# A change to a kernel

A Trainium2 kernel in raw Bass. Each change is traced through the code before it is run; then its result is given, and at the end why.

## The inputs

From the reference program:

~~~python
kernel_name = 'mk_adaln_ffn_d1_seqx_r8_fed4b7'
~~~

The reference program's inputs, by name, type and shape:

~~~text
x: float32 [32, 32, 512]
itok_B_2_6: int32 [32]
L0_cond_W_gate: float32 [1376, 512]
L0_cond_W_up: float32 [1376, 512]
L0_cond_W_down: float32 [512, 1376]
L0_cond_A_gate: float32 [1, 16, 16, 512]
L0_cond_B_gate: float32 [1, 16, 1376, 16]
L0_cond_A_up: float32 [1, 16, 16, 512]
L0_cond_B_up: float32 [1, 16, 1376, 16]
L0_cond_A_down: float32 [1, 16, 16, 1376]
L0_cond_B_down: float32 [1, 16, 512, 16]
L0_ffn_router_weight: float32 [64, 512]
L0_ffn_router_bias: float32 [64]
L0_ffn_expert_bias: float32 [64, 512]
~~~

## The kernel

This version passes the check below. Parts that the changes do not touch are left out, as marked.

~~~python
from contextlib import ExitStack
import concourse.bass as bass
from concourse import mybir
F32 = mybir.dt.float32
F32R = mybir.dt.float32r
I32 = mybir.dt.int32
ALU = mybir.AluOpType
ACT = mybir.ActivationFunctionType
AX_X = mybir.AxisListType.X
P = 128
SEQ = 32
RANK = 16
ADAPTERS = 16
H = 512
F = 1376
E = 64
BATCH = 32
TOKENS = BATCH * SEQ
HC = H // P
FC = -(-F // P)
ROWS = P // RANK
GT = ROWS * SEQ
BT = 512
BLOCKS = TOKENS // BT
assert BLOCKS == 2
GB = BT // GT
BB = BT // SEQ
GROUPS = BLOCKS * GB
TC = BT // P
MATS = 2
GU = MATS * P
A_GU = MATS * HC * RANK
# ... lines 33 to 41 stand in the diff
        self.blk = blk
        self.known = first if pair is None else None
        self.j = first + run
        self.n = blk * FC + first + run
        self.slot = (blk * FC + first) % 2
        self.fills = (blk * FC + first) // 2 + 1 + (0 if pair is None else pair)
        self.first, self.pair = first, pair
    def shift(self, by):
        if self.known is not None and self.known + by >= FC:
            return Step(self.blk + 1, self.known + by - FC)
# ... lines 52 to 58 stand in the diff
        body(Step(blk, head, pair))
        body(Step(blk, head + 1, pair))
    for j in range(FC - tail, FC):
        body(Step(blk, j))
T_ORDER = [(0, 0), (0, 1)]
for _b in range(BLOCKS):
    T_ORDER += [(_b + 1, 0), (_b, 2), (_b + 1, 1)] if _b + 1 < BLOCKS else [(_b, 2)]
def t_count(blk, m):
    return T_ORDER.index((blk, m)) + 1
def build(nc, x_t, adapter, adapter_rows, lane, masks, w_in, a_tab, b_tab, b_down_tab, router_t, router_bias,
          expert_bias, out_t):
    ctx = ExitStack()
    with ctx:
        def sb(name, shape, dt=F32):
            return ctx.enter_context(nc.sbuf_tensor(name, shape, dt))
        def bank(name):
            return ctx.enter_context(nc.psum_tensor(name, [P, 512], F32))
        def sem(name):
            return ctx.enter_context(nc.semaphore(name))
        x_raw = sb("x_raw", [P, HC, BT])
        w_raw = [sb(f"w_raw{s}", [P, HC * GU + H]) for s in range(2)]
        b_raw = [sb(f"b_raw{s}", [P, GB, GU]) for s in range(2)]
        bd_raw = sb("bd_raw", [P, GB, H])
        a_raw = sb("a_raw", [P, BATCH, A_ROW])
        x_s = [[sb(f"x_{k}{b}", [P, HC, BT], F32R) for k in ("hi", "lo")] for b in range(BLOCKS)]
        w_s = [[sb(f"w_{k}{s}", [P, HC * GU + H], F32R) for k in ("hi", "lo")] for s in range(2)]
        b_s = [[sb(f"b_{k}{s}", [P, GB, GU], F32R) for k in ("hi", "lo")] for s in range(2)]
        ad_s = [[sb(f"ad_{k}{s}", [P, BB * RANK], F32R) for k in ("hi", "lo")] for s in range(2)]
        bd_s = [sb(f"bd_{k}", [P, GB, H], F32R) for k in ("hi", "lo")]
        agu_s = [sb(f"agu_{k}", [P, MATS * HC, BB * RANK], F32R) for k in ("hi", "lo")]
        t_s = [[sb(f"t{m}_{k}", [P, BT], F32R) for k in ("hi", "lo")] for m in range(3)]
        act_s = [[sb(f"act_{k}{s}", [P, BT], F32R) for k in ("hi", "lo")] for s in range(2)]
        t_f = sb("t_f", [P, BT])
        silu = sb("silu", [P, BT])
        act_f = sb("act_f", [P, BT])
        down = sb("down", [P, HC, BT])
# ... lines 95 to 114 stand in the diff
        idx_base = sb("idx_base", [P, GROUPS], I32)
        two_chunks = sb("two_chunks", [P, GB], I32)
        idx = [sb(f"idx{s}", [P, GB], I32) for s in range(2)]
        gate_ps = bank("gate_ps")
        up_ps = bank("up_ps")
# ... lines 120 to 127 stand in the diff
        a_loaded = [sem(f"a_loaded{b}") for b in range(BLOCKS)]
        adapter_loaded = sem("adapter_loaded")
        rows_loaded = sem("rows_loaded")
        mask_loaded = sem("mask_loaded")
        small_loaded = sem("small_loaded")
# ... lines 133 to 136 left out
        ones_ready = sem("ones_ready")
        x_hi = sem("x_hi")
        x_lo = sem("x_lo")
        agu_hi = sem("agu_hi")
        agu_lo = sem("agu_lo")
        gu_hi = sem("gu_hi")
        gu_lo = sem("gu_lo")
# ... lines 144 to 146 left out
        bd_lo = sem("bd_lo")
        t_masked = sem("t_masked")
        t_hi = sem("t_hi")
        t_lo = sem("t_lo")
        t_done = sem("t_done")
# ... lines 152 to 157 stand in the diff
        act_lo = sem("act_lo")
        block_done = sem("block_done")
        down_v = sem("down_v")
        down_a = sem("down_a")
        logits_done = sem("logits_done")
        router_step = sem("router_step")
# ... lines 164 to 170 stand in the diff
        scaled_p = sem("scaled_p")
        added_v = sem("added_v")
        added_p = sem("added_p")
        mix_done = sem("mix_done")
        mixed = sem("mixed")
        stored = sem("stored")
        def raw(tile):
            return tile.bitcast(F32)
        block = ctx.enter_context(nc.Block())
# ... lines 180 to 230 stand in the diff
            pool.wait_ge(step_ready, 1)
            pool.wait_ge(idx_ready, 2)
            def gather_b(st):
                if st.reuses():
                    pool.wait_ge(gu_lo, st.n - 1)
                at = idx[st.slot]
                if st.known is not None and st.known < 2:
                    nc.gpsimd.tensor_scalar(at[:, :], idx_base[:, st.blk * GB:(st.blk + 1) * GB], st.known * ADAPTERS * RANK,
                                            None, ALU.add).then_inc(idx_step, 1)
                else:
                    nc.gpsimd.tensor_tensor(at[:, :], at[:, :], two_chunks[:, :], ALU.add).then_inc(idx_step, 1)
                pool.wait_ge(idx_step, st.n + 1)
                pool.sem_inc(idx_taken, 1)
# ... lines 244 to 289 stand in the diff
                act_copy(w_s[s][0][:, 0:HC * GU], w_raw[s][:, 0:HC * GU])
                act.wait_ge(b_loaded[s], 16 * GB * st.fills)
# ... lines 292 to 297 stand in the diff
                act_copy(ad_s[s][0][:, :].rearrange("p (b r) -> p b r", r=RANK), a_down_of(st.blk, st.j)).then_inc(d_hi, 1)
            def t_head(blk, m):
                act.wait_ge(t_masked, t_count(blk, m))
                act_copy(t_s[m][0][:, :], t_f[:, :]).then_inc(t_hi, 1)
# ... lines 302 to 370 stand in the diff
                dve.wait_ge(d_hi, st.n + 1)
                sub(w_s[s][1][:, HC * GU:], w_raw[s][:, HC * GU:], w_s[s][0][:, HC * GU:])
                view = [t[:, :].rearrange("p (b r) -> p b r", r=RANK) for t in ad_s[s]]
                sub(view[1], a_down_of(st.blk, st.j), view[0]).then_inc(d_lo, 1)
            def t_split(src, blk, m):
                if t_count(blk, m) > 1:
                    dve.wait_ge(t_lo, t_count(blk, m) - 1)
                for g in range(GB):
                    cols = slice(g * GT, (g + 1) * GT)
                    last = nc.vector.tensor_tensor(t_f[:, cols], src[:, cols], block_diag, ALU.mult)
# ... lines 381 to 431 stand in the diff
            dve.wait_ge(t_done, 1)
# ... lines 433 to 480 stand in the diff
                pe.matmul(out, w[0], x[0], start=start, stop=False, skip_group_check=True)
                pe.matmul(out, w[0], x[1], start=False, stop=False, skip_group_check=True)
                return pe.matmul(out, w[1], x[0], start=False, stop=stop, skip_group_check=True)
            def both(pair, *at):
                return [t[at] for t in pair]
# ... lines 486 to 496 stand in the diff
                        last = three(aux_ps[:, g * GT:(g + 1) * GT],
                                     both(agu_s, ALLP, m * HC + c, slice(g * P, (g + 1) * P)),
# ... lines 499 to 524 stand in the diff
                pe.wait_ge(act_lo, st.n + 1)
                first = st.known == 0
# ... lines 527 to 539 stand in the diff
                pe.wait_ge(t_lo, t_count(blk, 2))
                for h in range(HC):
                    for g in range(GB):
# ... lines 543 to 588 stand in the diff
                down_step(Step(blk, FC - 1))
# ... lines 590 to 600 stand in the diff
    from concourse import mybir as mb
    from concourse.bass_utils import run_bass_kernel_spmd
    pre = "L0_cond_"
    get = {k: np.ascontiguousarray(v) for k, v in inputs.items()}
    pad = FC * P
# ... lines 606 to 609 left out
    x_t = get["x"].reshape(TOKENS, H).T.reshape(HC, P, TOKENS).transpose(1, 0, 2)
# ... lines 611 to 613 left out
    w_in = np.concatenate([gu, wd], axis=2)
# ... lines 615 to 618 left out
    a_tab = np.concatenate([a_gu, a_down], axis=2)
    b_gu = np.stack([hidden_major(get[pre + k][0].transpose(0, 2, 1), pad).reshape(ADAPTERS * RANK, FC, P)
                     for k in ("B_gate", "B_up")], axis=2)
    b_tab = b_gu.transpose(1, 0, 2, 3).reshape(FC * ADAPTERS * RANK, GU)
    b_down = get[pre + "B_down"][0].transpose(0, 2, 1).reshape(ADAPTERS * RANK, H)
    adapter = get["itok_B_2_6"].reshape(1, BATCH)
    adapter_rows = np.repeat(adapter[0], RANK).reshape(GROUPS, P).T
    lane = (np.arange(P) % RANK).astype(np.int32).reshape(P, 1)
# ... lines 627 to 633 stand in the diff
    arrays = {k: np.ascontiguousarray(v) for k, v in arrays.items()}
    nc = bacc.Bacc("TRN2", target_bir_lowering=False, num_devices=1)
    args = {k: nc.dram_tensor(k, v.shape, mb.dt.from_np(v.dtype), kind="ExternalInput").ap() for k, v in arrays.items()}
    out = nc.dram_tensor("out_t", (P, HC, TOKENS), mb.dt.float32, kind="ExternalOutput").ap()
    build(nc, out_t=out, **args)
    got = run_bass_kernel_spmd(nc, [arrays], core_ids=[0]).results[0]["out_t"]
    return got.transpose(2, 1, 0).reshape(BATCH, SEQ, H)
~~~

## The check

Each version is built for the chip and then run in the instruction-level simulator with its race detector on. The run must end, and the outputs must be finite and agree with the reference within bounds. A version can fail by a data race, a semaphore race, a deadlock, NaN or inf, wrong values, a read of memory that it has not written, or a refusal by the build. The simulator fills memory that was never written with NaN and refuses most reads of bytes that still belong to an earlier tile.

## Change 1, to the kernel above

~~~diff
--- before.py
+++ after.py
@@ -33,9 +33,11 @@
 A_ROW = A_GU + FC * RANK
 ALL = BLOCKS * FC
 LORA_SCALE = 0.5
-HEAD = 3
-TAIL = 2
-RS = 7
+HEAD = (3, 5)
+TAIL = (0, 2)
+RS = 6
+A_POOL = 6
+LOWEST = -3.4028235e38
 class Step:
     def __init__(self, blk, first, pair=None):
         run = 0 if pair is None else 2 * pair
@@ -52,7 +54,8 @@
         return Step(self.blk, self.first + by, self.pair)
     def reuses(self):
         return self.known is None or self.n >= 2
-def steps(eng, blk, body, head=HEAD, tail=TAIL):
+def steps(eng, blk, body, tail=None):
+    head, tail = HEAD[blk], TAIL[blk] if tail is None else tail
     for j in range(head):
         body(Step(blk, j))
     with eng.Fori(0, (FC - head - tail) // 2, 1) as pair:
@@ -95,20 +98,24 @@
         logits = sb("logits", [P, TC, E])
         probs = sb("probs", [P, TC, E])
         rest = sb("rest", [P, TC, E])
+        keep = sb("keep", [P, TC, E])
         weights = sb("weights", [P, TC, E])
-        row_max = sb("row_max", [P, TC])
         row_sum = sb("row_sum", [P, TC])
         row_inv = sb("row_inv", [P, TC])
         top8 = sb("top8", [P, TC, 8])
-        w_t = sb("w_t", [E, BT])
+        w_t = sb("w_t", [2 * E, BT], F32R)
         wsum = sb("wsum", [P, BT])
         mask = sb("mask", [P, GT + P])
         block_diag = mask[:, 0:GT]
         ident = mask[:, GT:GT + P]
-        ones = sb("ones", [E, P])
+        ident_r = sb("ident_r", [P, P], F32R)
+        ones = sb("ones", [2 * E, P], F32R)
         wr = sb("wr", [P, HC, E])
-        rbias = sb("rbias", [P, E])
-        ebias = sb("ebias", [E, H])
+        ones_row = sb("ones_row", [1, P])
+        rbias = sb("rbias", [1, TC * E])
+        ebias = sb("ebias", [2 * E, H])
+        ebias_hi = sb("ebias_hi", [2 * E, H], F32R)
+        ebias_lo = sb("ebias_lo", [E, H], F32R)
         lane_sb = sb("lane_sb", [P, 1], I32)
         rows_sb = sb("rows_sb", [P, GROUPS], I32)
         adapter_sb = sb("adapter_sb", [1, BATCH], I32)
@@ -120,8 +127,16 @@
         down_ps = [bank(f"down_ps{h}") for h in range(HC)]
         td_ps = bank("td_ps")
         aux_ps = bank("aux_ps")
+        x_first = sem("x_first")
+        gu_early = [sem(f"gu_early{s}") for s in range(2)]
+        early_hi = sem("early_hi")
+        early_lo = sem("early_lo")
+        a_loaded_p = sem("a_loaded_p")
+        ident_ready = sem("ident_ready")
+        ebias_hi_done = sem("ebias_hi_done")
+        ebias_lo_done = sem("ebias_lo_done")
         x_loaded = [sem(f"x_loaded{b}") for b in range(BLOCKS)]
-        x_again = [sem(f"x_again{b}") for b in range(BLOCKS)]
+        x_again = sem("x_again")
         w_loaded = [sem(f"w_loaded{s}") for s in range(2)]
         b_loaded = [sem(f"b_loaded{s}") for s in range(2)]
         bd_loaded = sem("bd_loaded")
@@ -152,6 +167,7 @@
         gate_done = sem("gate_done")
         up_done = sem("up_done")
         down_done = sem("down_done")
+        td_done = sem("td_done")
         silu_done = sem("silu_done")
         mul_done = sem("mul_done")
         act_hi = sem("act_hi")
@@ -164,7 +180,8 @@
         exp_done = sem("exp_done")
         weights_done = sem("weights_done")
         wt_done = sem("wt_done")
-        wt_copied = sem("wt_copied")
+        wt_hi = sem("wt_hi")
+        wt_lo = sem("wt_lo")
         wsum_done = sem("wsum_done")
         wsum_copied = sem("wsum_copied")
         scaled_v = sem("scaled_v")
@@ -180,51 +197,52 @@
         @block.sync
         def _(sp):
             sp.dma_start(adapter_sb[:, :], adapter).then_inc(adapter_loaded, 16)
-            sp.dma_start(rows_sb[:, :], adapter_rows).then_inc(rows_loaded, 16)
-            sp.dma_start(lane_sb[:, :], lane).then_inc(rows_loaded, 16)
-            sp.dma_start(x_raw[:, :, :], x_t[:, :, 0:BT]).then_inc(x_loaded[0], 16)
+            sp.dma_start(x_raw[:, 0:1, :], x_t[:, 0:1, 0:BT]).then_inc(x_first, 16)
+            def w_row(j):
+                return w_in[bass.ds(j, 1), :, :].rearrange("a p n -> (a p) n")
             def load_w(st):
                 if st.reuses():
                     sp.wait_ge(d_lo, st.n - 1)
-                sp.dma_start(w_raw[st.slot][:, :], w_in[bass.ds(st.j, 1), :, :].rearrange("a p n -> (a p) n")).then_inc(w_loaded[st.slot], 16)
-            def load_a(blk, b):
-                which = sp.value_load(adapter_sb[0:1, bass.ds(b, 1)], min_val=0, max_val=ADAPTERS - 1)
-                sp.dma_start(a_raw[:, bass.ds(b, 1), :].rearrange("p b n -> p (b n)"),
-                             a_tab[bass.ds(which, 1), :, :].rearrange("a p n -> (a p) n")).then_inc(a_loaded[blk], 16)
-            load_w(Step(0, 0))
-            load_w(Step(0, 1))
+                sp.dma_start(w_raw[st.slot][:, :], w_row(st.j)).then_inc(w_loaded[st.slot], 16)
+            def load_a(start, count, loaded):
+                which = [sp.value_load(adapter_sb[0:1, bass.ds(start + k, 1)], min_val=0, max_val=ADAPTERS - 1)
+                         for k in range(count)]
+                for k in range(count):
+                    sp.dma_start(a_raw[:, bass.ds(start + k, 1), :].rearrange("p b n -> p (b n)"),
+                                 a_tab[bass.ds(which[k], 1), :, :].rearrange("a p n -> (a p) n")).then_inc(loaded, 16)
+            sp.dma_start(w_raw[0][:, 0:HC * GU], w_in[0, :, 0:HC * GU]).then_inc(gu_early[0], 16)
+            sp.dma_start(rows_sb[:, :], adapter_rows).then_inc(rows_loaded, 16)
+            sp.dma_start(lane_sb[:, :], lane).then_inc(rows_loaded, 16)
+            sp.dma_start(x_raw[:, 1:, :], x_t[:, 1:, 0:BT]).then_inc(x_loaded[0], 16)
+            sp.dma_start(w_raw[1][:, 0:HC * GU], w_in[1, :, 0:HC * GU]).then_inc(gu_early[1], 16)
+            sp.wait_ge(adapter_loaded, 16)
+            with sp.Fori(0, 2, 1) as part:
+                load_a((BB - A_POOL) // 2 * part, (BB - A_POOL) // 2, a_loaded[0])
             sp.dma_start(mask[:, :], masks).then_inc(mask_loaded, 16)
-            sp.wait_ge(adapter_loaded, 16)
-            with sp.Fori(0, BB, 1) as b:
-                load_a(0, b)
-            for dst, src in ((wr[:, :, :], router_t), (rbias[:, :], router_bias), (ebias[:, :], expert_bias)):
+            for s in range(2):
+                sp.dma_start(w_raw[s][:, HC * GU:], w_in[s, :, HC * GU:]).then_inc(w_loaded[s], 16)
+            load_w(Step(0, 2))
+            for dst, src in ((wr[:, :, :], router_t), (rbias[:, :], router_bias), (ebias[0:E, :], expert_bias),
+                             (ebias[E:2 * E, :], expert_bias)):
                 sp.dma_start(dst, src).then_inc(small_loaded, 16)
             sp.wait_ge(x_lo, 1)
             sp.dma_start(x_raw[:, :, :], x_t[:, :, BT:2 * BT]).then_inc(x_loaded[1], 16)
-            load_w(Step(0, 2))
-            with sp.Fori(BB, BATCH, 1) as b:
-                load_a(1, b)
             with sp.Fori(0, (FC - 3) // 2, 1) as pair:
                 load_w(Step(0, 3, pair))
                 load_w(Step(0, 4, pair))
+                load_a(BB + 4 * pair, 4, a_loaded[1])
             load_w(Step(1, 0))
             sp.wait_ge(x_lo, 2)
-            sp.dma_start(x_raw[:, :, :], x_t[:, :, 0:BT]).then_inc(x_again[0], 16)
+            sp.dma_start(x_raw[:, :, :], x_t[:, :, 0:BT]).then_inc(x_again, 16)
             with sp.Fori(0, (FC - 1) // 2, 1) as pair:
                 load_w(Step(1, 1, pair))
                 load_w(Step(1, 2, pair))
             for blk in range(BLOCKS):
+                result = down if blk == BLOCKS - 1 else x_raw
                 for h in range(HC):
                     sp.wait_ge(mixed, blk * HC + h + 1)
-                    sp.dma_start(out_t[:, h:h + 1, blk * BT:(blk + 1) * BT], x_raw[:, h:h + 1, :]).then_inc(stored, 16)
-                if blk == 0:
-                    sp.wait_ge(stored, HC * 16)
-                    sp.dma_start(x_raw[:, :, :], x_t[:, :, BT:2 * BT]).then_inc(x_again[1], 16)
+                    sp.dma_start(out_t[:, h:h + 1, blk * BT:(blk + 1) * BT], result[:, h:h + 1, :]).then_inc(stored, 16)
             sp.wait_ge(stored, BLOCKS * HC * 16)
-        def residual(tt, blk, h, sem_scaled, sem_added, wait, count):
-            tt(down[:, h, :], down[:, h, :], wsum[:, :], ALU.mult).then_inc(sem_scaled, 1)
-            wait(sem_scaled, count)
-            tt(x_raw[:, h, :], x_raw[:, h, :], down[:, h, :], ALU.add).then_inc(sem_added, 1)
         @block.gpsimd
         def _(pool):
             nc.gpsimd.memset(two_chunks[:, :], 2 * ADAPTERS * RANK).then_inc(step_ready, 1)
@@ -244,46 +262,72 @@
                 for g in range(GB):
                     pool.indirect_dma_start(b_raw[st.slot][:, g, :], None, b_tab[:, :],
                                             bass.IndirectOffsetOnAxis(ap=at[:, g:g + 1], axis=0)).then_inc(b_loaded[st.slot], 16)
-            def sum_residual(blk):
-                pool.wait_ge(wsum_copied, blk + 1)
-                pool.wait_ge(down_a, 2 * blk + 2)
-                pool.wait_ge(x_again[blk], 16)
-                for h in (2, 3):
-                    residual(nc.gpsimd.tensor_tensor, blk, h, scaled_p, added_p, pool.wait_ge, 2 * blk + h - 1)
+            def load_a(start, count):
+                which = [pool.value_load(adapter_sb[0:1, bass.ds(start + k, 1)], min_val=0, max_val=ADAPTERS - 1)
+                         for k in range(count)]
+                for k in range(count):
+                    pool.dma_start(a_raw[:, bass.ds(start + k, 1), :].rearrange("p b n -> p (b n)"),
+                                   a_tab[bass.ds(which[k], 1), :, :].rearrange("a p n -> (a p) n")).then_inc(a_loaded_p, 16)
+            def scale_rows(blk, h):
+                nc.gpsimd.tensor_tensor(down[:, h, :], down[:, h, :], wsum[:, :], ALU.mult).then_inc(scaled_p, 1)
+            def body(st):
+                if st.n == 1 and st.known is not None:
+                    pool.wait_ge(adapter_loaded, 16)
+                    with pool.Fori(0, 2, 1) as part:
+                        load_a(BB - A_POOL + A_POOL // 2 * part, A_POOL // 2)
+                gather_b(st)
+                if st.known == 1:
+                    if st.blk:
+                        pool.wait_ge(bd_lo, st.blk)
+                    for g in range(GB):
+                        col = st.blk * GB + g
+                        pool.indirect_dma_start(bd_raw[:, g, :], None, b_down_tab[:, :],
+                                                bass.IndirectOffsetOnAxis(ap=idx_base[:, col:col + 1], axis=0)).then_inc(bd_loaded, 16)
+                if st.blk and st.known == 4:
+                    pool.wait_ge(wsum_copied, st.blk)
+                    pool.wait_ge(down_a, 2 * st.blk)
+                    pool.wait_ge(down_v, 2 * st.blk)
+                    pool.wait_ge(x_again, 16)
+                    for h in range(HC):
+                        scale_rows(st.blk - 1, h)
+                        pool.wait_ge(scaled_p, h + 1)
+                        nc.gpsimd.tensor_tensor(x_raw[:, h, :], x_raw[:, h, :], down[:, h, :], ALU.add).then_inc(added_p, 1)
             for blk in range(BLOCKS):
-                def body(st):
-                    gather_b(st)
-                    if st.known == 1:
-                        if st.blk:
-                            pool.wait_ge(bd_lo, st.blk)
-                        for g in range(GB):
-                            col = st.blk * GB + g
-                            pool.indirect_dma_start(bd_raw[:, g, :], None, b_down_tab[:, :],
-                                                    bass.IndirectOffsetOnAxis(ap=idx_base[:, col:col + 1], axis=0)).then_inc(bd_loaded, 16)
-                    if st.blk and st.known == 4:
-                        sum_residual(st.blk - 1)
-                steps(pool, blk, body, head=5)
-            sum_residual(BLOCKS - 1)
+                steps(pool, blk, body, tail=0)
+            pool.wait_ge(wsum_copied, BLOCKS)
+            pool.wait_ge(down_a, 2 * BLOCKS)
+            pool.wait_ge(down_v, 2 * BLOCKS)
+            for h in (2, 3):
+                scale_rows(BLOCKS - 1, h)
         def act_copy(dst, src):
             return nc.scalar.activation(dst, src, ACT.Copy)
         def a_down_of(blk, j):
             return a_raw[:, blk * BB:(blk + 1) * BB, bass.ds(A_GU + j * RANK, RANK)]
-        def a_gu_of(blk, k):
-            return a_raw[:, blk * BB:(blk + 1) * BB, k * RANK:(k + 1) * RANK]
+        def a_gu_of(blk, m):
+            at = a_raw[:, blk * BB:(blk + 1) * BB, m * HC * RANK:(m + 1) * HC * RANK]
+            return at.rearrange("p b (c r) -> p c b r", r=RANK)
+        def agu_at(k, m):
+            return agu_s[k][:, m * HC:(m + 1) * HC, :].rearrange("p c (b r) -> p c b r", r=RANK)
+        def gate_bank(st):
+            return down_ps[2] if st.known == 1 and st.blk == 0 else gate_ps
+        def up_bank(st):
+            return down_ps[3] if st.known == 1 and st.blk == 0 else up_ps
         @block.scalar
         def _(act):
-            def split_x(blk):
-                act.wait_ge(x_loaded[blk], 16)
-                act_copy(x_s[blk][0][:, :, :], x_raw[:, :, :]).then_inc(x_hi, 1)
             def split_agu(blk):
-                act.wait_ge(a_loaded[blk], 16 * BB)
+                act.wait_ge(a_loaded[blk], 16 * (BB if blk else BB - A_POOL))
                 if blk:
                     act.wait_ge(t_done, 2 * blk)
-                for k in range(MATS * HC):
-                    last = act_copy(agu_s[0][:, k, :].rearrange("p (b r) -> p b r", r=RANK), a_gu_of(blk, k))
-                last.then_inc(agu_hi, 1)
+                if not blk:
+                    act.wait_ge(a_loaded_p, 16 * A_POOL)
+                for m in range(MATS):
+                    act_copy(agu_at(0, m), a_gu_of(blk, m)).then_inc(agu_hi, 1)
             def split_gu(st):
                 s, n = st.slot, st.n
+                if not st.reuses():
+                    act.wait_ge(b_loaded[s], 16 * GB)
+                    act_copy(b_s[s][0][:, :, :], b_raw[s][:, :, :]).then_inc(gu_hi, 1)
+                    return
                 act.wait_ge(w_loaded[s], 16 * st.fills)
                 if st.reuses():
                     act.wait_ge(up_done, n - 1)
@@ -292,6 +336,7 @@
                 act_copy(b_s[s][0][:, :, :], b_raw[s][:, :, :]).then_inc(gu_hi, 1)
             def split_d(st):
                 s, n = st.slot, st.n
+                act.wait_ge(w_loaded[s], 16 * st.fills)
                 if st.reuses():
                     act.wait_ge(down_done, n - 1)
                 act_copy(w_s[s][0][:, HC * GU:], w_raw[s][:, HC * GU:])
@@ -302,69 +347,80 @@
             def router_exp(blk):
                 act.wait_ge(router_step, RS * blk + 3)
                 nc.scalar.activation(probs[:, :, :], logits[:, :, :], ACT.Exp).then_inc(exp_done, 1)
-            def copy_wt(blk):
+            def head_wt(blk):
                 act.wait_ge(wt_done, blk + 1)
-                act_copy(w_t[:, :], aux_ps[0:E, :]).then_inc(wt_copied, 1)
+                act_copy(w_t[0:E, :], aux_ps[0:E, :]).then_inc(wt_hi, 1)
             def copy_wsum(blk):
                 act.wait_ge(wsum_done, blk + 1)
-                act_copy(wsum[:, :], aux_ps[:, :]).then_inc(wsum_copied, 1)
-            split_x(0)
+                act_copy(wsum[:, :], (aux_ps if blk < BLOCKS - 1 else td_ps)[:, :]).then_inc(wsum_copied, 1)
+            act.wait_ge(x_first, 16)
+            for c in range(HC):
+                if c == 1:
+                    act.wait_ge(x_loaded[0], 16)
+                act_copy(x_s[0][0][:, c, :], x_raw[:, c, :])
+                if c == 0:
+                    act.wait_ge(gu_early[0], 16)
+                act_copy(w_s[0][0][:, c * GU:(c + 1) * GU], w_raw[0][:, c * GU:(c + 1) * GU]).then_inc(early_hi, 1)
+            act.wait_ge(gu_early[1], 16)
+            act_copy(w_s[1][0][:, 0:HC * GU], w_raw[1][:, 0:HC * GU]).then_inc(early_hi, 1)
             split_gu(Step(0, 0))
             split_agu(0)
             t_head(0, 0)
             t_head(0, 1)
+            split_gu(Step(0, 1))
             for blk in range(BLOCKS):
                 def body(st):
+                    if st.blk and st.known == 2:
+                        copy_wsum(st.blk - 1)
                     split_d(st)
-                    if not (st.blk == BLOCKS - 1 and st.known == FC - 1):
+                    if not (st.known == FC - 1 or st.known == 0 and not st.blk):
                         split_gu(st.shift(1))
                     act.wait_ge(gate_done, st.n + 1)
-                    nc.scalar.activation(silu[:, :], gate_ps[:, :], ACT.Silu).then_inc(silu_done, 1)
+                    nc.scalar.activation(silu[:, :], gate_bank(st)[:, :], ACT.Silu).then_inc(silu_done, 1)
                     act.wait_ge(mul_done, st.n + 1)
                     act_copy(act_s[st.slot][0][:, :], act_f[:, :]).then_inc(act_hi, 1)
-                    if st.blk == 0 and st.known == 1:
-                        split_x(1)
                     if st.blk == 0 and st.known == 2:
-                        split_agu(1)
+                        act.wait_ge(x_loaded[1], 16)
+                        act_copy(x_s[1][0][:, :, :], x_raw[:, :, :]).then_inc(x_hi, 1)
+                        act.wait_ge(small_loaded, 64)
+                        act.wait_ge(mask_loaded, 16)
+                        act_copy(ebias_hi[:, :], ebias[:, :]).then_inc(ebias_hi_done, 1)
+                        act_copy(ident_r[:, :], ident).then_inc(ident_ready, 1)
                     if st.known == 2:
                         act.wait_ge(bd_loaded, 16 * GB * (st.blk + 1))
                         if st.blk:
-                            act.wait_ge(block_done, st.blk)
+                            act.wait_ge(block_done, HC * st.blk)
                         act_copy(bd_s[0][:, :, :], bd_raw[:, :, :]).then_inc(bd_hi, 1)
                     if st.blk and st.known == 0:
                         router_exp(st.blk - 1)
                     if st.blk and st.known == 1:
-                        copy_wt(st.blk - 1)
-                        copy_wsum(st.blk - 1)
+                        head_wt(st.blk - 1)
                 steps(act, blk, body)
                 if blk + 1 < BLOCKS:
+                    split_agu(blk + 1)
                     t_head(blk + 1, 0)
                 t_head(blk, 2)
                 if blk + 1 < BLOCKS:
                     t_head(blk + 1, 1)
-                act.wait_ge(block_done, blk + 1)
-                for h in (2, 3):
+                for h in (0, 2):
+                    act.wait_ge(block_done, HC * blk + h + 1)
                     act_copy(down[:, h, :], down_ps[h][:, :]).then_inc(down_a, 1)
             router_exp(BLOCKS - 1)
-            copy_wt(BLOCKS - 1)
+            head_wt(BLOCKS - 1)
             copy_wsum(BLOCKS - 1)
         @block.vector
         def _(dve):
             def sub(dst, src, head):
                 return nc.vector.tensor_tensor(dst, src, raw(head), ALU.subtract)
-            def split_x(blk):
-                dve.wait_ge(x_hi, blk + 1)
-                sub(x_s[blk][1][:, :, :], x_raw[:, :, :], x_s[blk][0][:, :, :]).then_inc(x_lo, 1)
             def split_agu(blk):
-                dve.wait_ge(agu_hi, blk + 1)
-                for k in range(MATS * HC):
-                    view = [t[:, k, :].rearrange("p (b r) -> p b r", r=RANK) for t in agu_s]
-                    last = sub(view[1], a_gu_of(blk, k), view[0])
-                last.then_inc(agu_lo, 1)
+                for m in range(MATS):
+                    dve.wait_ge(agu_hi, MATS * blk + m + 1)
+                    sub(agu_at(1, m), a_gu_of(blk, m), agu_at(0, m)).then_inc(agu_lo, 1)
             def split_gu(st):
                 s = st.slot
                 dve.wait_ge(gu_hi, st.n + 1)
-                sub(w_s[s][1][:, 0:HC * GU], w_raw[s][:, 0:HC * GU], w_s[s][0][:, 0:HC * GU])
+                if st.reuses():
+                    sub(w_s[s][1][:, 0:HC * GU], w_raw[s][:, 0:HC * GU], w_s[s][0][:, 0:HC * GU])
                 sub(b_s[s][1][:, :, :], b_raw[s][:, :, :], b_s[s][0][:, :, :]).then_inc(gu_lo, 1)
             def split_d(st):
                 s = st.slot
@@ -381,51 +437,49 @@
                 last.then_inc(t_masked, 1)
                 dve.wait_ge(t_hi, t_count(blk, m))
                 sub(t_s[m][1][:, :], t_f[:, :], t_s[m][0][:, :]).then_inc(t_lo, 1)
-            def tokens_experts(v):
-                return v.unsqueeze(2).to_broadcast([P, TC, E])
             def router(blk):
                 base = RS * blk
+                sums = aux_ps[:, 0:TC * E].rearrange("p (c e) -> p c e", e=E)
                 dve.wait_ge(logits_done, blk + 1)
-                dve.wait_ge(small_loaded, 48)
-                nc.vector.tensor_tensor(logits[:, :, :], aux_ps[:, 0:TC * E].rearrange("p (c e) -> p c e", e=E),
-                                        rbias[:, :].unsqueeze(1).to_broadcast([P, TC, E]), ALU.add).then_inc(router_step, 1)
+                for c in range(TC):
+                    last = nc.vector.max(top8[:, c, :], sums[:, c, :])
+                last.then_inc(router_step, 1)
                 dve.wait_ge(router_step, base + 1)
-                nc.vector.tensor_reduce(row_max[:, :], logits[:, :, :], AX_X, ALU.max).then_inc(router_step, 1)
-                dve.wait_ge(router_step, base + 2)
-                nc.vector.tensor_tensor(logits[:, :, :], logits[:, :, :], tokens_experts(row_max[:, :]),
+                nc.vector.tensor_tensor(logits[:, :, :], sums, top8[:, :, 0:1].to_broadcast([P, TC, E]),
                                         ALU.subtract).then_inc(router_step, 1)
+                for c in range(TC):
+                    last = nc.vector.match_replace(rest[:, c, :], top8[:, c, :], sums[:, c, :], LOWEST)
+                last.then_inc(router_step, 1)
+                dve.wait_ge(router_step, base + 3)
+                nc.vector.tensor_tensor(keep[:, :, :], sums, rest[:, :, :], ALU.not_equal).then_inc(router_step, 1)
                 dve.wait_ge(exp_done, blk + 1)
+                nc.vector.tensor_reduce(row_sum[:, :], probs[:, :, :], AX_X, ALU.add).then_inc(router_step, 1)
+                dve.wait_ge(router_step, base + 5)
+                nc.vector.reciprocal(row_inv[:, :], row_sum[:, :]).then_inc(router_step, 1)
+                dve.wait_ge(router_step, base + RS)
                 for c in range(TC):
-                    nc.vector.max(top8[:, c, :], probs[:, c, :])
-                nc.vector.tensor_reduce(row_sum[:, :], probs[:, :, :], AX_X, ALU.add).then_inc(router_step, 1)
-                dve.wait_ge(router_step, base + 4)
-                nc.vector.reciprocal(row_inv[:, :], row_sum[:, :]).then_inc(router_step, 1)
-                for c in range(TC):
-                    last = nc.vector.match_replace(rest[:, c, :], top8[:, c, :], probs[:, c, :], 0.0)
-                last.then_inc(router_step, 1)
-                dve.wait_ge(router_step, base + 6)
-                nc.vector.tensor_tensor(rest[:, :, :], probs[:, :, :], rest[:, :, :], ALU.subtract).then_inc(router_step, 1)
-                dve.wait_ge(router_step, base + RS)
-                nc.vector.tensor_tensor(weights[:, :, :], rest[:, :, :], tokens_experts(row_inv[:, :]),
-                                        ALU.mult).then_inc(weights_done, 1)
-            def sum_residual(blk):
-                dve.wait_ge(wsum_copied, blk + 1)
-                dve.wait_ge(x_again[blk], 16)
-                for h in (0, 1):
-                    residual(nc.vector.tensor_tensor, blk, h, scaled_v, added_v, dve.wait_ge, 2 * blk + h + 1)
+                    nc.vector.scalar_tensor_tensor(weights[:, c, :], probs[:, c, :], row_inv[:, c:c + 1], keep[:, c, :],
+                                                   ALU.mult, ALU.mult).then_inc(weights_done, 1)
+            def rest_wt(blk):
+                dve.wait_ge(wt_hi, blk + 1)
+                nc.vector.tensor_tensor(w_t[E:2 * E, :], aux_ps[0:E, :], raw(w_t[0:E, :]), ALU.subtract).then_inc(wt_lo, 1)
             def mix(blk, h):
                 dve.wait_ge(mix_done, blk * HC + h + 1)
-                if h < 2:
-                    dve.wait_ge(added_v, 2 * blk + h + 1)
-                else:
-                    dve.wait_ge(added_p, 2 * blk + h - 1)
+                dve.wait_ge(added_p, h + 1)
                 nc.vector.tensor_tensor(x_raw[:, h, :], aux_ps[:, :], x_raw[:, h, :], ALU.add).then_inc(mixed, 1)
             dve.wait_ge(rows_loaded, 32)
             nc.vector.tensor_scalar(rows_sb[:, :], rows_sb[:, :], RANK, None, ALU.mult).then_inc(idx_ready, 1)
-            nc.vector.memset(ones[:, :], 1.0).then_inc(ones_ready, 1)
+            nc.vector.memset(raw(ones[:, :]), 1.0).then_inc(ones_ready, 1)
+            nc.vector.memset(ones_row[:, :], 1.0).then_inc(ones_ready, 1)
             dve.wait_ge(idx_ready, 1)
             nc.vector.tensor_tensor(idx_base[:, :], rows_sb[:, :], lane_sb[:, :].to_broadcast([P, GROUPS]), ALU.add).then_inc(idx_ready, 1)
-            split_x(0)
+            for c in range(HC):
+                dve.wait_ge(early_hi, c + 1)
+                sub(x_s[0][1][:, c, :], x_raw[:, c, :], x_s[0][0][:, c, :])
+                at = slice(c * GU, (c + 1) * GU)
+                sub(w_s[0][1][:, at], w_raw[0][:, at], w_s[0][0][:, at]).then_inc(early_lo, 1)
+            dve.wait_ge(early_hi, HC + 1)
+            sub(w_s[1][1][:, 0:HC * GU], w_raw[1][:, 0:HC * GU], w_s[1][0][:, 0:HC * GU]).then_inc(early_lo, 1)
             split_gu(Step(0, 0))
             split_agu(0)
             dve.wait_ge(mask_loaded, 16)
@@ -433,48 +487,66 @@
             t_split(aux_ps, 0, 0)
             dve.wait_ge(t_done, 2)
             t_split(aux_ps, 0, 1)
+            split_gu(Step(0, 1))
             for blk in range(BLOCKS):
                 def body(st):
+                    if st.blk and st.known == 3:
+                        mix(st.blk - 1, 2)
+                    split_d(st)
+                    if not (st.known == FC - 1 or st.known == 0 and not st.blk):
+                        split_gu(st.shift(1))
                     if st.blk and st.known == 2:
-                        sum_residual(st.blk - 1)
-                    split_d(st)
-                    if not (st.blk == BLOCKS - 1 and st.known == FC - 1):
-                        split_gu(st.shift(1))
+                        mix(st.blk - 1, 0)
+                    if st.blk and st.known == 3:
+                        mix(st.blk - 1, 3)
                     dve.wait_ge(silu_done, st.n + 1)
                     dve.wait_ge(up_done, st.n + 1)
                     if st.known is None or st.n >= 1:
                         dve.wait_ge(act_lo, st.n)
-                    nc.vector.tensor_tensor(act_f[:, :], up_ps[:, :], silu[:, :], ALU.mult).then_inc(mul_done, 1)
+                    nc.vector.tensor_tensor(act_f[:, :], up_bank(st)[:, :], silu[:, :], ALU.mult).then_inc(mul_done, 1)
                     dve.wait_ge(act_hi, st.n + 1)
                     sub(act_s[st.slot][1][:, :], act_f[:, :], act_s[st.slot][0][:, :]).then_inc(act_lo, 1)
-                    if st.blk == 0 and st.known == 1:
-                        split_x(1)
                     if st.blk == 0 and st.known == 2:
-                        split_agu(1)
+                        dve.wait_ge(x_hi, 1)
+                        sub(x_s[1][1][:, :, :], x_raw[:, :, :], x_s[1][0][:, :, :]).then_inc(x_lo, 1)
+                        dve.wait_ge(ebias_hi_done, 1)
+                        sub(ebias_lo[:, :], ebias[0:E, :], ebias_hi[0:E, :]).then_inc(ebias_lo_done, 1)
                     if st.known == 2:
                         dve.wait_ge(bd_hi, st.blk + 1)
                         sub(bd_s[1][:, :, :], bd_raw[:, :, :], bd_s[0][:, :, :]).then_inc(bd_lo, 1)
                     if st.blk and st.known == 0:
                         router(st.blk - 1)
+                    if st.blk and st.known == 1:
+                        rest_wt(st.blk - 1)
                     if st.blk and st.known == 2:
-                        for h in range(HC):
-                            mix(st.blk - 1, h)
+                        mix(st.blk - 1, 1)
                 steps(dve, blk, body)
+                if blk + 1 < BLOCKS:
+                    split_agu(blk + 1)
                 if blk + 1 < BLOCKS:
                     dve.wait_ge(t_done, 2 * blk + 3)
                     t_split(aux_ps, blk + 1, 0)
-                dve.wait_ge(down_done, FC * (blk + 1))
+                dve.wait_ge(td_done, GB * FC * (blk + 1))
                 t_split(td_ps, blk, 2)
                 if blk + 1 < BLOCKS:
                     dve.wait_ge(t_done, 2 * blk + 4)
                     t_split(aux_ps, blk + 1, 1)
-                dve.wait_ge(block_done, blk + 1)
-                for h in (0, 1):
+                for h in (1, 3):
+                    dve.wait_ge(block_done, HC * blk + h + 1)
                     nc.vector.tensor_copy(down[:, h, :], down_ps[h][:, :]).then_inc(down_v, 1)
-            router(BLOCKS - 1)
-            sum_residual(BLOCKS - 1)
+            blk = BLOCKS - 1
+            router(blk)
+            rest_wt(blk)
+            dve.wait_ge(wsum_copied, BLOCKS)
+            dve.wait_ge(down_a, 2 * BLOCKS)
             for h in range(HC):
-                mix(BLOCKS - 1, h)
+                if h < 2:
+                    nc.vector.tensor_tensor(down[:, h, :], down[:, h, :], wsum[:, :], ALU.mult).then_inc(scaled_v, 1)
+                    dve.wait_ge(scaled_v, h + 1)
+                else:
+                    dve.wait_ge(scaled_p, HC * blk + h - 1)
+                dve.wait_ge(mix_done, HC * blk + h + 1)
+                nc.vector.tensor_tensor(down[:, h, :], down_ps[h][:, :], down[:, h, :], ALU.add).then_inc(mixed, 1)
         @block.tensor
         def _(pe):
             def three(out, w, x, start=False, stop=False):
@@ -486,11 +558,12 @@
             ALLP = slice(None)
             def a_x(blk, m):
                 if m == 0:
-                    pe.wait_ge(agu_lo, blk + 1)
-                    pe.wait_ge(x_lo, blk + 1)
+                    pe.wait_ge(agu_lo, MATS * blk + 1)
                     if blk:
+                        pe.wait_ge(x_lo, blk)
                         pe.wait_ge(t_masked, t_count(blk - 1, 1))
                 else:
+                    pe.wait_ge(agu_lo, MATS * blk + 2)
                     pe.wait_ge(t_masked, t_count(blk, 0))
                 for g in range(GB):
                     for c in range(HC):
@@ -499,26 +572,49 @@
                                      both(x_s[blk], ALLP, c, slice(g * GT, (g + 1) * GT)),
                                      start=(c == 0), stop=(c == HC - 1))
                 last.then_inc(t_done, 1)
-            def project(blk, m, s, out):
-                for c in range(HC):
-                    at = c * GU + m * P
-                    three(out[:, :], both(w_s[s], ALLP, slice(at, at + P)), both(x_s[blk], ALLP, c, ALLP), start=(c == 0))
+            def w_x(blk, m, s, out, c):
+                at = c * GU + m * P
+                three(out[:, :], both(w_s[s], ALLP, slice(at, at + P)), both(x_s[blk], ALLP, c, ALLP), start=(c == 0))
+            def b_a_x(m, s, out):
                 for g in range(GB):
                     cols = slice(g * GT, (g + 1) * GT)
                     last = three(out[:, cols], both(b_s[s], ALLP, g, slice(m * P, (m + 1) * P)), both(t_s[m], ALLP, cols),
                                  stop=(g == GB - 1))
                 return last
-            def gate_up(st):
+            def project(blk, m, s, out):
+                for c in range(HC):
+                    w_x(blk, m, s, out, c)
+                return b_a_x(m, s, out)
+            def gate(st):
                 pe.wait_ge(gu_lo, st.n + 1)
                 if st.known == 0:
                     pe.wait_ge(t_lo, t_count(st.blk, 1))
-                later = st.known is None or st.n >= 1
-                if later:
-                    pe.wait_ge(silu_done, st.n)
+                pe.wait_ge(silu_done, st.n)
                 project(st.blk, 0, st.slot, gate_ps).then_inc(gate_done, 1)
-                if later:
-                    pe.wait_ge(mul_done, st.n)
+            def up(st):
+                pe.wait_ge(mul_done, st.n)
                 project(st.blk, 1, st.slot, up_ps).then_inc(up_done, 1)
+            def first_steps():
+                for j in range(2):
+                    st = Step(0, j)
+                    for c in range(HC):
+                        if c == 0 or j == 0:
+                            pe.wait_ge(early_lo, (c if j == 0 else HC) + 1)
+                        w_x(0, 0, st.slot, gate_bank(st), c)
+                        w_x(0, 1, st.slot, up_bank(st), c)
+                a_x(0, 0)
+                a_x(0, 1)
+                for j in range(2):
+                    st = Step(0, j)
+                    pe.wait_ge(gu_lo, j + 1)
+                    if j == 0:
+                        pe.wait_ge(t_lo, t_count(0, 0))
+                    b_a_x(0, st.slot, gate_bank(st)).then_inc(gate_done, 1)
+                    if j == 0:
+                        pe.wait_ge(t_lo, t_count(0, 1))
+                    b_a_x(1, st.slot, up_bank(st)).then_inc(up_done, 1)
+                pe.wait_ge(silu_done, 2)
+                pe.wait_ge(mul_done, 2)
             def down_step(st):
                 s = st.slot
                 pe.wait_ge(d_lo, st.n + 1)
@@ -527,13 +623,13 @@
                 if first and st.blk:
                     pe.wait_ge(down_v, 2 * st.blk)
                     pe.wait_ge(down_a, 2 * st.blk)
+                for g in range(GB):
+                    cols = slice(g * GT, (g + 1) * GT)
+                    three(td_ps[:, cols], both(ad_s[s], ALLP, slice(g * P, (g + 1) * P)), both(act_s[s], ALLP, cols),
+                          start=first and g == 0).then_inc(td_done, 1)
                 for h in range(HC):
                     at = HC * GU + h * P
-                    three(down_ps[h][:, :], both(w_s[s], ALLP, slice(at, at + P)), both(act_s[s], ALLP, ALLP), start=first)
-                for g in range(GB):
-                    cols = slice(g * GT, (g + 1) * GT)
-                    last = three(td_ps[:, cols], both(ad_s[s], ALLP, slice(g * P, (g + 1) * P)), both(act_s[s], ALLP, cols),
-                                 start=first and g == 0)
+                    last = three(down_ps[h][:, :], both(w_s[s], ALLP, slice(at, at + P)), both(act_s[s], ALLP, ALLP), start=first)
                 last.then_inc(down_done, 1)
             def b_down(blk):
                 pe.wait_ge(bd_lo, blk + 1)
@@ -543,46 +639,61 @@
                         cols = slice(g * GT, (g + 1) * GT)
                         last = three(down_ps[h][:, cols], both(bd_s, ALLP, g, slice(h * P, (h + 1) * P)), both(t_s[2], ALLP, cols),
                                      stop=True)
-                last.then_inc(block_done, 1)
+                    last.then_inc(block_done, 1)
             def router_logits(blk):
-                pe.wait_ge(down_v, 2 * blk + 2)
-                pe.wait_ge(down_a, 2 * blk + 2)
-                pe.wait_ge(small_loaded, 48)
-                for t in range(TC):
-                    for c in range(HC):
+                pe.wait_ge(small_loaded, 64)
+                pe.wait_ge(ones_ready, 2)
+                pe.matmul(aux_ps[:, 0:TC * E], ones_row[:, :], rbias[:, :], start=True, stop=False, skip_group_check=True)
+                for c in range(HC):
+                    pe.wait_ge((down_a, down_v)[c % 2], 2 * blk + c // 2 + 1)
+                    for t in range(TC):
                         last = pe.matmul(aux_ps[:, t * E:(t + 1) * E], down[:, c, t * P:(t + 1) * P], wr[:, c, :],
-                                         start=(c == 0), stop=(c == HC - 1))
+                                         start=False, stop=(c == HC - 1), skip_group_check=True)
                 last.then_inc(logits_done, 1)
             def turn_weights(blk):
-                pe.wait_ge(weights_done, blk + 1)
                 for t in range(TC):
+                    pe.wait_ge(weights_done, TC * blk + t + 1)
                     last = pe.transpose(aux_ps[0:E, t * P:(t + 1) * P], weights[:, t, :], ident)
                 last.then_inc(wt_done, 1)
-            def weight_sums(blk):
-                pe.wait_ge(wt_copied, blk + 1)
-                pe.wait_ge(ones_ready, 1)
-                pe.matmul(aux_ps[:, :], ones[:, :], w_t[:, :], start=True, stop=True).then_inc(wsum_done, 1)
-            def bias_mix(blk, h):
+            def weight_sums(blk, out):
+                pe.wait_ge(wt_lo, blk + 1)
+                pe.matmul(out[:, :], ones[:, :], w_t[:, :], start=True, stop=True).then_inc(wsum_done, 1)
+            def bias_mix(h, out, start):
+                cols = slice(h * P, (h + 1) * P)
+                pe.matmul(out[:, :], ebias_hi[:, cols], w_t[:, :], start=start, stop=False, skip_group_check=True)
+                pe.matmul(out[:, :], ebias_lo[:, cols], w_t[0:E, :], start=False, stop=True,
+                          skip_group_check=True).then_inc(mix_done, 1)
+            def mix_earlier(blk, h):
                 if h == 0:
                     pe.wait_ge(wsum_copied, blk + 1)
+                    pe.wait_ge(ebias_lo_done, 1)
                 else:
                     pe.wait_ge(mixed, blk * HC + h)
-                pe.matmul(aux_ps[:, :], ebias[:, h * P:(h + 1) * P], w_t[:, :], start=True, stop=True).then_inc(mix_done, 1)
-            a_x(0, 0)
-            a_x(0, 1)
+                bias_mix(h, aux_ps, True)
+            first_steps()
             for blk in range(BLOCKS):
                 def body(st):
-                    gate_up(st)
-                    if st.known != 0:
-                        down_step(st.shift(-1))
-                    elif st.blk:
+                    if st.blk == 0 and st.known == 0:
+                        return
+                    early = st.blk == 0 and st.known == 1
+                    if not early:
+                        gate(st)
+                    if st.blk and st.known in (2, 3):
+                        mix_earlier(st.blk - 1, 0 if st.known == 2 else 3)
+                    if not early:
+                        up(st)
+                    if st.blk and st.known == 0:
                         router_logits(st.blk - 1)
                     if st.blk and st.known == 1:
                         turn_weights(st.blk - 1)
-                        weight_sums(st.blk - 1)
                     if st.blk and st.known == 2:
-                        for h in range(HC):
-                            bias_mix(st.blk - 1, h)
+                        mix_earlier(st.blk - 1, 1)
+                    if st.known != 0:
+                        down_step(st.shift(-1))
+                    if st.blk and st.known == 1:
+                        weight_sums(st.blk - 1, aux_ps)
+                    if st.blk and st.known == 2:
+                        mix_earlier(st.blk - 1, 2)
                 steps(pe, blk, body, tail=0)
                 if blk + 1 < BLOCKS:
                     a_x(blk + 1, 0)
@@ -590,11 +701,16 @@
                 if blk + 1 < BLOCKS:
                     a_x(blk + 1, 1)
                 b_down(blk)
-            router_logits(BLOCKS - 1)
-            turn_weights(BLOCKS - 1)
-            weight_sums(BLOCKS - 1)
+            blk = BLOCKS - 1
+            router_logits(blk)
+            pe.wait_ge(ident_ready, 1)
             for h in range(HC):
-                bias_mix(BLOCKS - 1, h)
+                pe.matmul(down_ps[h][:, :], ident_r[:, :], x_s[blk][0][:, h, :], start=True, stop=False, skip_group_check=True)
+                pe.matmul(down_ps[h][:, :], ident_r[:, :], x_s[blk][1][:, h, :], start=False, stop=False, skip_group_check=True)
+            turn_weights(blk)
+            weight_sums(blk, td_ps)
+            for h in range(HC):
+                bias_mix(h, down_ps[h], False)
 def kernel(**inputs):
     import numpy as np
     import concourse.bacc as bacc
@@ -627,7 +743,7 @@
     row, col = np.arange(P)[:, None], np.arange(GT)[None, :]
     masks = np.concatenate([np.where(row // RANK == col // SEQ, LORA_SCALE, 0.0), np.eye(P)], axis=1).astype(np.float32)
     router_t = get["L0_ffn_router_weight"].T.reshape(HC, P, E).transpose(1, 0, 2)
-    router_bias = np.broadcast_to(get["L0_ffn_router_bias"], (P, E))
+    router_bias = np.tile(get["L0_ffn_router_bias"], TC).reshape(1, TC * E)
     arrays = dict(x_t=x_t, adapter=adapter, adapter_rows=adapter_rows, lane=lane, masks=masks, w_in=w_in, a_tab=a_tab,
                   b_tab=b_tab, b_down_tab=b_down, router_t=router_t, router_bias=router_bias,
                   expert_bias=get["L0_ffn_expert_bias"])
~~~

### Trace

1. Hunks in order.
- Constants: HEAD=(3,5), TAIL=(0,2), RS 7→6, A_POOL=6, LOWEST.
- `steps`: head and tail per block.
- Tiles: `keep`, w_t [128,512] F32R, ident_r, ones [128,128] F32R, ones_row, rbias [1,256], ebias [128,512], ebias_hi/lo; row_max gone.
- Semaphores: x_first, gu_early, early_hi/lo, a_loaded_p, ident_ready, ebias_*, single x_again, td_done, wt_hi/wt_lo.
- SP: early loads split, a_tab loads in loops, stores from x_raw or down.
- Pool: six adapter rows, the residual of block 0, scaling for h 2,3 at the end.
- ACT, DVE: early splits, router rewritten, mixing reordered.
- PE: first two steps use down_ps[2], down_ps[3], td product first, router bias as a matmul, final mix into down_ps.
- Host: router_bias [1,256].

2. Loop counts. FC = ceil(1376/128) = 11. Block 0: head 3, tail 0, 8/2 = 4 pairs, steps 3..10. Block 1: head 5, tail 2, 4/2 = 2 pairs, steps 5..8, then 9, 10. Pool and PE use tail=0: block 0 head 3, 4 pairs; block 1 head 5, 6/2 = 3 pairs, 5..10. All divide evenly. Slots: Step(0,3,pair) has (0+3)%2 = 1, n=3+2·pair; fills = 3//2+1+pair = 2+pair, and n=3 is slot 1's second fill. Step(1,5): 16%2 = 0, fills 9; n=16 is slot 0's ninth. Both hold.

3. Does ACT's or DVE's `split_gu(st.shift(1))` cross a block inside a runtime loop? In block 0 the last pair's second body is first=4, pair=3, n=10, known None. shift(1) gives Step(0, 5, 3): j = 11, n = 11, slot = 5%2 = 1, fills = 5//2+1+3 = 6. Step(1,0) has n=11, slot 1, fills 11//2+1 = 6. They agree, and split_gu uses slot, n and fills but not j. The skip for `known == FC-1` applies only to tail steps: block 1 n=21 is a known tail step on ACT and DVE, so it is skipped. Block 0's step 10 is not skipped and delivers n=11. At n=0 the shift is skipped because Step(0,1) was split beforehand. Closed.

4. PE `shift(-1)` at block 0 step 3: known None gives Step(0,2,pair), slot 0, n = 2+2·pair; `first = st.known == 0` is False. Block 1 step 5 gives Step(1,4,pair), slot (11+4)%2 = 1, n=15. down_step(Step(1,0)) is issued at known 1, with first True. In block 0 down_step(Step(0,0)) comes at known 1 after first_steps. Gate and up for j=1 used down_ps[2] and [3]; the start there overwrites them. Were they read? `silu_done` ≥ 2 and `mul_done` ≥ 2 close first_steps, so both readers have finished.

5. But can silu_done reach 2 before any down_step? ACT body(0): split_d(0) needs w_loaded, not PE. silu needs gate_done 1. mul_done 1 comes from DVE after up_done 1; act_hi 1. Body(1): split_d(1), then split_gu(Step(0,2)), which waits `up_done` ≥ 1 (n-1 = 1) and w_loaded[0] ≥ 32: fills 2. SP's load_w(0,2) waits d_lo ≥ 1, from DVE body(0). Then silu 2. DVE body(1) splits d(1), gu(2), then mul. act_s slots 0 and 1 are both free. No cycle.

6. w_loaded[0] first fill: the down columns load adds 16, then load_w adds 16 more, to 32. The early gu part has its own semaphore. Is gu_early count clean? One increment each. ACT waits gu_early before copying. b_raw for n=1: split_gu waits b_loaded[1] ≥ 16·GB. gathers: `reuses()` False, no wait.

7. SP order: load_w(Step(0,2)) waits for d_lo 1, which needs DVE past split_agu, t_split, hence a_loaded. SP issues ten rows before: BB=16, A_POOL=6, two loops of 5. start = 5·part. Pool: 10+3·part, 3 each, rows 10..15. mask is loaded before load_w too. Good. The later rows: 4 pairs of 4, start 16+4·pair, up to 31; total a_loaded[1] 16·16 matches `16*BB`. The count a_loaded[0] ≥ 160, a_loaded_p ≥ 96 match.

8. Is Pool's a-load reached? `st.n == 1 and st.known is not None`. gather_b(0) first needs idx_ready 2, from DVE after rows_loaded 32. Fine. Pool `pool.wait_ge(idx_step, st.n+1)` is old.

9. x: SP writes x_raw for block 1 after x_lo 1. x_lo 1 now comes at block 0 known 2 from DVE after x_hi, and x_hi waits x_loaded[1], which SP issues only after `sp.wait_ge(x_lo, 1)`. This is a question of who raises x_lo. The old `split_x(0)` on DVE ended `.then_inc(x_lo, 1)` and is removed. Its replacement is `sub(x_s[0][1][:, c, :], ...)` without an increment, followed by one on `early_lo`. The only remaining producer is `sub(x_s[1][1]...).then_inc(x_lo, 1)`, after `dve.wait_ge(x_hi, 1)`. x_hi's only producer is ACT's copy after `act.wait_ge(x_loaded[1], 16)`.

10. Following it by hand: SP issues everything through the four small loads, then stands at `sp.wait_ge(x_lo, 1)` with x_lo = 0. The x_loaded[1] load is the next SP line. ACT in body n=2 stands in split_gu(Step(0,3)) at w_loaded[1] ≥ 32, with w_loaded[1] = 16: the next slot 1 load is behind that SP wait too, and so is x_loaded[1]. DVE in body n=2 stands in split_gu(Step(0,3)) at gu_hi ≥ 4, before its x_hi wait. The cycle is SP → DVE → ACT → SP. No other printed x_lo increment exists; PE waits on `x_lo, blk`, that is 1, which fits a single increment, and SP's later `wait_ge(x_lo, 2)` could never be met either. The lines left out inside the kernel are semaphore declarations by position, and the engine bodies are all in the printed parts.

11. Does anything order SP otherwise? SP's waits run in stream order, and the DMA follows the wait on the same queue, so it cannot be issued first. The two x_lo waits are context lines, unchanged by the diff.

12. Earlier failures before the stall. Early copies: ACT waits x_first, then x_loaded[0] before chunk 1, and gu_early[0] before w; DVE follows on early_hi c+1; PE on early_lo c+1. aux_ps is written by a_x(0,0) and then a_x(0,1) after t_masked 1. down_ps[2], [3] close by step 4. Gate and up of n=2 wait silu_done 2 and mul_done 2. DVE's x_raw reads in the early splits finish with nothing rewriting x_raw, since SP never passes. No race appears there.

13. Build legality. `w_t[E:2 * E]` starts at partition 64 while the inputs are PSUM and one SBUF view at partition 0, so a VectorE op has one tensor from PSUM, which the Trainium skill's PSUM page allows. `keep` likewise takes one PSUM and one SBUF input. The bias matmul has K=1 and 256 columns, 1 KiB, inside a bank. `scalar_tensor_tensor` has SBUF inputs all starting at partition 0. The down_ps and td_ps outputs are 512 fp32 columns, one bank each. Space: ident_r 512 B, ebias_hi and ebias_lo 2 KiB each, keep 1 KiB, ones_row 512 B, against rbias growing from 256 B to 1 KiB, are small; the total cannot be formed from what is printed without the lines left out, and no new operand looks refused.

14. Remaining places, briefly: td_done gives GB per step, and `GB * FC * (blk + 1)` matches; block_done HC per block matches `HC * blk + h + 1`; weights_done TC per block matches; router_step makes six increments (max, subtract, replace, keep, sum, reciprocal) and RS = 6. These are consistent but lie beyond the stall.

15. Weighing: the cycle among SP, DVE and ACT behind SP's x_lo wait holds on every schedule and is reached in block 0, step 2, before the router or mixing code runs. Build refusal or a race ahead of it is only a residual possibility. The expected result is that the run stops with engines waiting for ever.

Verdict before the run: it deadlocks (chance of passing: 3 in 100).

### Result

The version was refused by the build.

~~~text
AssertionError: ran out of SBUF while allocating tensor ebias (dt.float32[128, 512]); need 2048B, have 1696B (base=227648, top=229344)
  line 754, in kernel: build(nc, out_t=out, **args)
  line 116, in build: ebias = sb("ebias", [2 * E, H])
  line 76, in sb: return ctx.enter_context(nc.sbuf_tensor(name, shape, dt))
~~~

## Trying a fix

The message gives `ebias`: 2048 bytes needed, 1696 left (229344 less 227648). Its widening kept 2048 bytes per partition; the change's new tiles crowded it out. After it come `ebias_hi` and `ebias_lo`, 4096, and about 320 for lane and index tiles: 4768 bytes short. `keep`, `ident_r`, `ones_row` and `rbias` add more before it. A repair must free 4768 while keeping `ebias_hi` and `ebias_lo` for block 1. The raw bias dies in block 0 step 2, before `down` is first written, so it takes `down[:, 0, :]`. Router stages run in turn, so `probs` takes `logits`, `keep` and `weights` take `rest`: 5120 bytes freed. Steps 9 to 11 found the next fault: `x_lo` counts one split. The first SP wait moves to `early_lo`, the second to 1.

~~~diff
--- before.py
+++ after.py
@@ -97,8 +97,8 @@
         down = sb("down", [P, HC, BT])
         logits = sb("logits", [P, TC, E])
-        probs = sb("probs", [P, TC, E])
+        probs = logits
         rest = sb("rest", [P, TC, E])
-        keep = sb("keep", [P, TC, E])
-        weights = sb("weights", [P, TC, E])
+        keep = rest
+        weights = rest
         row_sum = sb("row_sum", [P, TC])
         row_inv = sb("row_inv", [P, TC])
@@ -114,5 +114,5 @@
         ones_row = sb("ones_row", [1, P])
         rbias = sb("rbias", [1, TC * E])
-        ebias = sb("ebias", [2 * E, H])
+        ebias = down[:, 0, :]
         ebias_hi = sb("ebias_hi", [2 * E, H], F32R)
         ebias_lo = sb("ebias_lo", [E, H], F32R)
@@ -226,5 +226,5 @@
                              (ebias[E:2 * E, :], expert_bias)):
                 sp.dma_start(dst, src).then_inc(small_loaded, 16)
-            sp.wait_ge(x_lo, 1)
+            sp.wait_ge(early_lo, HC + 1)
             sp.dma_start(x_raw[:, :, :], x_t[:, :, BT:2 * BT]).then_inc(x_loaded[1], 16)
             with sp.Fori(0, (FC - 3) // 2, 1) as pair:
@@ -233,5 +233,5 @@
                 load_a(BB + 4 * pair, 4, a_loaded[1])
             load_w(Step(1, 0))
-            sp.wait_ge(x_lo, 2)
+            sp.wait_ge(x_lo, 1)
             sp.dma_start(x_raw[:, :, :], x_t[:, :, 0:BT]).then_inc(x_again, 16)
             with sp.Fori(0, (FC - 1) // 2, 1) as pair:
~~~

Allocation should end near 228992, about 352 bytes under the top. The shared router tiles are rewritten in place or after the transposes that `wt_done` and `wt_hi` order. ACT overwrites `down[:, 0, :]` only after `block_done`, which follows DVE's bias split. `early_lo` at 5 covers every block 0 read of `x_raw` and does not depend on the load behind it. Untested matmul operands, register use and semaphore orders remain the main risk. Chance of passing: 77 in 100.

The patched version was refused by the build.

~~~text
ValueError: Cannot take boolean of RuntimeValue at compile time! Try & or | instead
  line 246, in build: @block.gpsimd
  line 296, in _: steps(pool, blk, body, tail=0)
  line 62, in steps: body(Step(blk, head, pair))
  line 274, in body: if st.n == 1 and st.known is not None:
~~~

### A second try, on top of the first

The run shows the first fault gone: every SBUF tile is allocated, SP's program is traced, and another fault the shortage hid stops the build in Pool's. In `steps`, the paired loop calls `body(Step(blk, head, pair))`. `run = 2 * pair` makes `st.n` a RuntimeValue there, and the change's line `if st.n == 1 and st.known is not None` tests it first, so `and` asks for its truth before the guard can speak. A repair must decide from build-time values first. Swapping the operands does so: `known` is None in the loop, and `n` is a plain integer wherever `known` is set, so only step 1 of block 0 still loads the rows. `reuses` and DVE's `st.known is None or st.n >= 1` already put the guard first; the other branches test `known`, `blk` or literals.

~~~diff
--- before.py
+++ after.py
@@ -272,5 +272,5 @@
                 nc.gpsimd.tensor_tensor(down[:, h, :], down[:, h, :], wsum[:, :], ALU.mult).then_inc(scaled_p, 1)
             def body(st):
-                if st.n == 1 and st.known is not None:
+                if st.known is not None and st.n == 1:
                     pool.wait_ge(adapter_loaded, 16)
                     with pool.Fori(0, 2, 1) as part:
~~~

With the guard first, the runtime steps skip the test and Pool's six rows load once, before the gather of step 1, as intended. No other printed branch takes the truth of a runtime value. The ACT, DVE and PE programs have still to be traced by the build, and the `early_lo` wait and the shared tiles have not yet run, so a further hidden fault is the risk; the counts recounted by hand agree. Chance of passing: 77 in 100.

The patched version passed the check.

The run confirms that the patched version builds and passes; it was not run on a chip. The patch cures the build's two refusals and keeps the change's schedule. It gives up separate `probs`, `keep`, `weights` and `ebias` tiles. The wait for `early_lo` at `HC + 1` also takes in the split of `w_raw[1]`, which `x_raw` does not need; `HC` would do. The larger count adds no order: `load_w(Step(0, 2))`, earlier on SP, already waits for `d_lo` at 1, which DVE raises after all five splits. No run tested that hunk alone, and no run showed the `x_lo` stall.

## Why change 1 failed

A tile keeps its bytes on all partitions, however few it uses. By the Trainium skill's SBUF page, 224 KiB less 16 KiB of descriptor scratch is usable. The change adds 6896 bytes net; about 2100 were free before it.

The second rule: a branch in the builder needs a value known at build time, and `and` tests its left operand first. The kernel before the change had no bare test of `st.n`.

On a chip. The build refuses this version, so no program exists and nothing reaches a chip.

The trace in hindsight. Step 13 went wrong. It called the additions "small" and said that "the total cannot be formed", yet every `sb(...)` line is printed, in the kernel or in the diff. The tiles ahead of `ebias` come to 211104 bytes, and those from `ebias` on bring the total to about 217.5 thousand, against about 208 KiB. Its sizes for the one-partition tiles, 512 bytes for `ones_row` and 1 KiB for `rbias`, were right.

Step 8 quoted `st.n == 1 and st.known is not None` and passed it without asking what `st.n` is in the paired loop.

Steps 9 to 11 hold by the code: `sp.wait_ge(x_lo, 1)` precedes the load that the one `x_lo` producer needs. The build stopped before that stall could run, and step 15 ranked it above a refusal. The patched version lacks it: SP waits there for `early_lo`, and later for `x_lo` at 1.

To carry over. When a change adds or widens SBUF tiles, add up all allocations in bytes per partition, one-partition tiles at full row size, before tracing semaphores. Then check that every Python branch reached from a runtime loop is decided by build-time values before it would test a runtime one. In raw Bass a refusal by the build comes ahead of any deadlock.
